# A change to a kernel

A Trainium2 kernel in raw Bass. Each change is traced through the code before it is run; then its result is given, and at the end why.

## The inputs

From the reference program:

~~~python
kernel_name = 'mk_audio_tower_d2_tok_audfeat1024_r4_3ebbc2'
~~~

The reference program's inputs, by name, type and shape:

~~~text
x: float32 [64, 375, 256]
L0_tok_conv_w: float32 [256, 256, 2]
L0_tok_conv_b: float32 [256]
L0_tok_ln_gamma: float32 [256]
L0_tok_ln_beta: float32 [256]
L0_attn_qkv_proj: float32 [768, 256]
L0_attn_qkv_bias: float32 [768]
L0_attn_out_proj: float32 [256, 256]
L0_attn_out_bias: float32 [256]
L0_ffn_w_gate: float32 [704, 256]
L0_ffn_w_up: float32 [704, 256]
L0_ffn_w_down: float32 [256, 704]
L1_attn_omega: float32 [64, 64]
L1_attn_wq: float32 [1024, 256]
L1_attn_wk: float32 [1024, 256]
L1_attn_wv: float32 [1024, 256]
L1_attn_wo: float32 [256, 1024]
L1_attn_bo: float32 [256]
L1_ffn_ln_gamma: float32 [256]
L1_ffn_ln_beta: float32 [256]
L1_ffn_fc1_q: int32 [256, 1024]
L1_ffn_fc1_scales: float32 [2, 1024]
L1_ffn_fc1_bias: float32 [1024]
L1_ffn_fc2_q: int32 [1024, 256]
L1_ffn_fc2_scales: float32 [8, 256]
L1_ffn_fc2_bias: float32 [256]
~~~

## The kernel

This version passes the check below. Parts that the changes do not touch are left out, as marked.

~~~python
import numpy as np
from contextlib import ExitStack
import concourse.bass as bass
from concourse import mybir
fp32 = mybir.dt.float32
fp32r = mybir.dt.float32r
int32 = mybir.dt.int32
ALU = mybir.AluOpType
ACT = mybir.ActivationFunctionType
AX = mybir.AxisListType
BATCH, SEQ, DM = 64, 375, 256
TOK = (SEQ + 1) // 2
EPS = 1e-5
KC = DM // 128
# ... lines 15 to 19 left out
BLOCK = 16
F0C = [(c * 128, min(128, F0 - c * 128)) for c in range((F0 + 127) // 128)]
GROUPS = (F0 + 127) // 128
# ... lines 23 to 38 left out
NT = QT * 128
# ... lines 40 to 47 left out
def wait_for(eng, sem, count, last, per=1):
    if isinstance(count, int):
        count = min(count, last)
        if count <= 0:
            return
    eng.wait_ge(sem, count * per)
class Steps:
    def __init__(self, eng, sem, tile, per):
        self.eng, self.sem, self.base, self.n, self.per = eng, sem, tile * per, 0, per
    def add(self, instruction):
        instruction.then_inc(self.sem, 1)
        self.n += 1
    def wait(self):
        self.eng.wait_ge(self.sem, self.base + self.n)
# ... lines 62 to 64 left out
    def end(self):
        assert self.n == self.per, (self.n, self.per)
# ... lines 67 to 81 stand in the diff
                             small[:rows, k, :nb].unsqueeze(2).broadcast_to([rows, nb, BLOCK]), ALU.mult)
def fp4_round2(dve, st, v, m, out):
    st.add(dve.scalar_tensor_tensor(v, m, MAGIC, v, ALU.max, ALU.subtract))
    st.wait()
    st.add(dve.scalar_tensor_tensor(out, m, MAGIC, v, ALU.max, ALU.subtract))
# ... lines 87 to 104 left out
def layer0(nc, x, conv_w, conv_b, tok_g, tok_b, qkv_w, q_b, k_b, v_b, out_w, out_b, gate_w, up_w, down_w,
           h2_dram, ident, eps, exponent, w1, w1_loaded, wq, wk, wv, wo):
    with ExitStack() as ctx:
        def sb(name, shape, dt=fp32):
            return ctx.enter_context(nc.sbuf_tensor(name, shape, dt))
        def sem(name):
            return ctx.enter_context(nc.semaphore(name))
        conv_sb = sb("conv_sb", [128, 2 * KC, DM])
# ... lines 113 to 124 stand in the diff
        ln1 = sb("ln1", [128, DM])
        ln1T = sb("ln1T", [128, KC, 128])
# ... lines 127 to 137 left out
        ln2 = sb("ln2", [128, DM])
        xq = sb("xq", [128, DM])
        xqT = sb("xqT_hi", [128, KC, 128], fp32r), sb("xqT_lo", [128, KC, 128], fp32r)
# ... lines 141 to 147 stand in the diff
        binade_x, small_x = sb("binade_x", [128, DM]), sb("small_x", [128, 3, DM // BLOCK])
        stats, moments, rstd = sb("stats", [128, 3, 6]), sb("moments", [128, 3, 2]), sb("rstd", [128, 3, 1])
        nbias = sb("nbias", [128, 3, 1])
        psum = [ctx.enter_context(nc.psum_tensor(f"bank{i}", [128, 512], fp32)) for i in range(2)]
        tp, cv = psum
        sc = ctx.enter_context(nc.psum_tensor("sc", [128, 2, 512], fp32))
        pt = ctx.enter_context(nc.psum_tensor("pt", [128, 2, 512], fp32))
# ... lines 155 to 160 stand in the diff
        wraw = {"gate": sb("graw", [128, GROUPS, DM]), "up": sb("uraw", [128, GROUPS, DM]), "down": sb("draw", [128, KC, F0])}
        wflat = {n: t[:].rearrange("p j k -> p (j k)") for n, t in wraw.items()}
        width = {"gate": GROUPS * DM, "up": GROUPS * DM, "down": KC * F0}
        wsmall_t = {n: sb(f"{n}_small", [128, 3, width[n] // BLOCK]) for n in wraw}
# ... lines 165 to 176 stand in the diff
        def exists(t, lag):
            return not isinstance(t, int) or 0 <= t - lag < TILES
        def wait(eng, name, count, per=1):
            wait_for(eng, S[name], count, TILES, per)
        def wait_step(eng, name, tile, per, k):
            if isinstance(tile, int) and not 0 <= tile < TILES:
# ... lines 183 to 185 left out
        def bank_free(eng, t, prior, others):
            for name, tile, per, k in prior + (others if isinstance(t, int) else []):
                wait_step(eng, name, tile, per, k)
# ... lines 189 to 202 left out
        with nc.Block() as block:
# ... lines 204 to 210 stand in the diff
                    wait(sp, "h2_ready", w + 1)
                    for j in range(2):
                        dst = h2_dram[:, bass.ds(2 * w + j, 1), :].rearrange("b a d -> b (a d)")
                        sp.dma_start(dst, h2[par][64 * j:64 * j + 64, :]).then_inc(S[f"h2_stored{par}"], 16)
# ... lines 215 to 219 left out
                def weights(t):
                    if t == 0:
                        sp.dma_start(conv_sb[:], conv_w.rearrange("(c p) n -> p c n", p=128)).then_inc(wconv, 16)
                        load(0, 0)
                        for n, src in (("gate", gate_w), ("up", up_w)):
                            rows = 128 * (GROUPS - 1)
                            sp.dma_start(wraw[n][:, 0:GROUPS - 1, :], src[0:rows, :].rearrange("(j p) k -> p j k", p=128))\
                                .then_inc(W[n]["loaded"], 16)
                            sp.dma_start(wraw[n][0:LAST, GROUPS - 1, :], src[rows:F0, :]).then_inc(W[n]["loaded"], 16)
                            if n == "gate":
                                for dst, v in ((convb_bc, conv_b), (tokg_bc, tok_g), (tokb_bc, tok_b)):
                                    sp.dma_start(dst[:], row_bc(v, 128)).then_inc(wsmall, 16)
                                for dst, v in ((qb_col, q_b), (kb_col, k_b), (vb_col, v_b)):
                                    sp.dma_start(dst[:], v).then_inc(wsmall, 16)
                                for dst, v in ((q_sb, qkv_w[0]), (k_sb, qkv_w[1]), (v_sb, qkv_w[2])):
                                    sp.dma_start(dst[:], v.rearrange("(c p) n -> p c n", p=128)).then_inc(wqkv, 16)
                                sp.dma_start(outw_sb[:], out_w.rearrange("(c p) n -> p c n", p=128)).then_inc(wout, 16)
                                sp.dma_start(outb_bc[:], row_bc(out_b, 128)).then_inc(wout, 16)
                        sp.dma_start(wraw["down"][:], down_w.rearrange("(c p) k -> p c k", p=128)).then_inc(W["down"]["loaded"], 16)
                    if t == 5:
                        for dst, v in (("wq_sb", wq), ("wk_sb", wk), ("wv_sb", wv), ("wo_sb", wo)):
                            sp.dma_start(w1[dst][:], v.rearrange("(c p) n -> p c n", p=128)).then_inc(w1_loaded, 16)
                slots(sp, slot, weights)
                for par in range(2):
                    wait_stored(sp, "h2_stored", TILES - 2 + (TILES + par) % 2, par)
            @block.tensor
            def _(pe):
# ... lines 247 to 251 left out
                def v_product(t):
# ... lines 253 to 259 left out
                                                 start=c == 0, stop=c == KC - 1)
# ... lines 261 to 270 stand in the diff
                              [("attT_copied", t - 3, 1, 1), ("xqT_split", t - 4, 1, 1)])
                    wait(pe, "xq_ready", t - 2)
                    transposes(tp, [(128 * c, xq[:, 128 * c:128 * (c + 1)]) for c in range(KC)], "xq_transposed")
                def scores(t):
                    if isinstance(t, int) and t == 1:
                        pe.wait_ge(wfold, 6 + 2 * KC)
                    wait(pe, "qk_copied", t, QK)
                    wait(pe, "att_step", t - 1, ATT)
                    pe.sem_inc(S["scores_seen"], 1)
# ... lines 280 to 291 left out
                def gate(t, r):
                    if isinstance(t, int) and t == 3 and r == 0:
                        pe.wait_ge(wlow, 8)
# ... lines 295 to 306 left out
                def att_transpose(t):
                    bank_free(pe, t, [("xqT_split", t - 3, 1, 1)],
                              [("ln1T_copied", t - 1, 1, 1), ("attT_copied", t - 3, 1, 1)])
                    wait(pe, "att_step", t - 1, ATT)
                    av = att[:].rearrange("p h d -> p (h d)")
# ... lines 312 to 319 stand in the diff
                    last.then_inc(S["hq_transposed"], 1)
                def outproj(t):
                    bank_free(pe, t, [("y_step", t, YS, 1)], [("h2_ready", t - 5, 1, 1), ("h1_step", t - 3, H1S, 1)])
                    wait(pe, "attT_copied", t - 1)
                    for c in range(KC):
                        last = pe.matmul(cv[:, 0:DM], attT[:, c, :], outw_sb[:, c, :], start=c == 0, stop=c == KC - 1)
# ... lines 326 to 335 stand in the diff
                              [("xqT_split", t - 3, 1, 1), ("ln1T_copied", t - 1, 1, 1)])
                    wait(pe, "ln1_ready", t + 1)
                    transposes(tp, [(128 * c, ln1[:, 128 * c:128 * (c + 1)]) for c in range(KC)], "ln1_transposed")
# ... lines 339 to 345 stand in the diff
                                            P[:, 2 * i:2 * i + 2, :], ident[:])
                    last.then_inc(S["p_transposed"], 1)
                def qk_product(t):
                    if isinstance(t, int) and t == 0:
                        value_bias()
                        pe.wait_ge(wqkv, 16 * 3)
                    bank_free(pe, t, [("hh_step", t - 3, HH, 3)], [("qk_copied", t - 1, QK, QK)])
# ... lines 353 to 359 left out
                def pv_product(t, par):
                    wait(pe, "PT_copied", t)
# ... lines 362 to 409 left out
                def weight_rows(n, c, h):
                    for j in range(3 * h, 3 * h + 3):
                        rows = 128 if j < GROUPS - 1 else LAST
                        o = 128 * (j - 3 * h)
                        last = pe.transpose(pt[:, h, o:o + rows], wraw[n][0:rows, j, 128 * c:128 * (c + 1)],
                                            ident[0:rows, 0:rows])
                    last.then_inc(wtrans, 1)
# ... lines 417 to 423 stand in the diff
                    for c in range(KC):
                        last = pe.matmul(sc[:, 0, 0:DM], vb_wide[:, c, :], outw_sb[:, c, :], start=c == 0, stop=c == KC - 1)
                    last.then_inc(vbias, 1)
                def weight_jobs(n):
                    i = ("gate", "up").index(n)
                    pe.wait_ge(W[n]["ready"], 1)
                    pe.wait_ge(S["PT_copied"], 1)
                    for k in range(2 * KC):
                        if 4 * i + k >= 2:
                            pe.wait_ge(wlow, 4 * i + k - 1)
                        weight_rows(n, k // 2, k % 2)
                def down_jobs():
                    pe.wait_ge(W["down"]["ready"], 1)
                    pe.wait_ge(S["PT_copied"], 3)
# ... lines 438 to 444 stand in the diff
                        last.then_inc(wtrans, 1)
                slots(pe, slot, weights)
            @block.scalar
            def _(act):
                def copy(dst, src, done):
                    act.activation(dst, src, ACT.Copy).then_inc(S[done], 1)
# ... lines 451 to 464 left out
                def h1_copy(t, par):
                    wait_step(act, "h1_step", t - 3, H1S, 1)
                    wait(act, "h2_ready", t - 4)
                    copy(h1b[par][:], h1[par][:], "h1b_ready")
# ... lines 469 to 484 left out
                def att_copy(t):
                    wait(act, "att_transposed", t - 1)
                    wait(act, "outproj_done", t - 2)
                    copy(attT[:], tp[:, 0:256], "attT_copied")
                def exponentials(t):
                    wait(act, "shift_step", t, SHIFT)
                    act.activation(P[:], P[:], ACT.Exp, scale=SCALE0).then_inc(S["probs_ready"], 1)
# ... lines 492 to 499 stand in the diff
                    copy(ln1T[:], tp[:, 0:256], "ln1T_copied")
                    if isinstance(t, int) and t == 0:
                        weight_magnitude("gate")
                def probs_copy(t):
                    wait(act, "p_transposed", t)
                    wait(act, "pv_done", t - 1)
                    copy(PT[:].rearrange("p i t -> p (i t)"), pt[:].rearrange("p a b -> p (a b)"), "PT_copied")
# ... lines 507 to 509 left out
                def hq_magnitude(t):
                    wait(act, "hv_ready", t - 2)
                    wait(act, "hqb_step", t - 3, ROUND2_OPS)
                    magnitude(binade[:], hh[:], "habs_ready")
# ... lines 514 to 519 left out
                def ln0_normalize(t):
                    wait(act, "rs0", t + 1, 4)
                    wait(act, "gb_step", t, 3)
                    wait(act, "ln1_ready", t)
                    normalize(h0[:], y0[:], 0, "ln0")
                def ln1_normalize(t):
                    wait(act, "rs1", t + 1, 4)
                    wait(act, "ln1_transposed", t)
                    normalize(ln1[:], h0[:], 1, "ln1_ready")
                def ln2_normalize(t, par):
# ... lines 530 to 540 stand in the diff
                        down_copy()
                    if exists(t, 3):
# ... lines 543 to 553 left out
                    if isinstance(t, int) and t == 2:
                        weight_high("up")
                    if exists(t, 0):
# ... lines 557 to 572 stand in the diff
                    if isinstance(t, int) and t == 0:
                        weight_magnitude("up")
                    if isinstance(t, int) and t == 2:
                        weight_magnitude("down")
                def weight_magnitude(n):
                    act.wait_ge(W[n]["scaled"], 1)
# ... lines 579 to 584 stand in the diff
                    return slice(384 * h, min(F0, 384 * (h + 1)))
                def weight_high(n):
                    i = ("gate", "up").index(n)
                    for k in range(2 * KC):
# ... lines 589 to 591 left out
                        copy_weight((gate_w0, up_w0)[i][0][:, c, w], pt[:, h, 0:w.stop - w.start])
                def down_copy():
                    for c in range(KC):
                        k = slice(128 * c, 128 * (c + 1))
                        for h in range(2):
# ... lines 597 to 604 stand in the diff
            @block.vector
            def _(dve):
                def row_statistics(st, k, src):
                    st.wait()
                    st.add(dve.bn_stats(stats[:, k, :], src))
                def row_moments(st, k):
                    st.wait_alone(S["stats_seen"])
                    st.add(dve.bn_aggr(moments[:, k, :], stats[:, k, :]))
                    st.end()
                def hq_round(z):
                    wait(dve, "habs_ready", z + 1)
                    wait(dve, "hq_transposed", z)
# ... lines 617 to 619 left out
                def conv_read(t):
                    wait(dve, "conv_done", t + 1)
                    wait(dve, "ln0", t)
                    st = Steps(dve, S["y_step"], t, YS)
# ... lines 624 to 649 left out
                def hq_scales(z):
                    wait(dve, "hq_ready", z)
# ... lines 652 to 655 left out
                def h1_add(y, par):
                    wait(dve, "outproj_done", y + 1)
                    wait(dve, "gb_step", y + 1, 3)
                    wait(dve, "h1b_ready", y - 1)
                    st = Steps(dve, S["h1_step"], y, H1S)
                    st.add(dve.tensor_tensor(h1[par][:], cv[:, 0:DM], h0b[par][:], ALU.add))
                    return st
                def h2_add(w, par):
                    wait(dve, "down_done", w + 1)
# ... lines 665 to 676 stand in the diff
                def xq_round(y, st):
                    wait(dve, "xabs_ready", y + 1)
                    wait(dve, "xq_transposed", y)
                    fp4_round2(dve, st, ln2[:], binade_x[:], xq[:])
                    st.end()
                def att_divide(y):
# ... lines 683 to 686 left out
                    st.add(dve.reciprocal(rden[:], o[:, :, D0]))
                    st.wait()
                    st.add(dve.tensor_tensor(att[:], o[:, :, 0:D0], rden[:].unsqueeze(2).broadcast_to([128, H0, D0]),
                                             ALU.mult))
                    st.end()
                def xq_low(t):
# ... lines 693 to 698 stand in the diff
                    n_st.add(dve.bn_stats(stats[:, 1, :], h0[:]))
                    return n_st
                def slot(t, par):
# ... lines 702 to 706 left out
                    if exists(t, 0):
# ... lines 708 to 723 stand in the diff
                        dve.wait_ge(vbias, 1)
                        dve.tensor_tensor(outb_bc[:], outb_bc[:], sc[:, 0, 0:DM], ALU.add).then_inc(wfold, 1)
                        weight_scales("up", 2)
                        weight_round("gate")
                    if isinstance(t, int) and t == 1:
                        dve.wait_ge(S["rs1"], 4 * 2)
# ... lines 730 to 734 left out
                    if isinstance(t, int) and t == 2:
                        weight_low("up")
                    if exists(t, 3):
                        glu_gate(t - 3, 1)
# ... lines 739 to 748 stand in the diff
                        att_divide(t - 1)
                    if isinstance(t, int) and t == 2:
# ... lines 751 to 764 left out
                def weights(t):
                    if t == 0:
                        for n in ("gate", "up"):
                            dve.memset(wraw[n][LAST:128, GROUPS - 1, :], 0.0).then_inc(wpad, 1)
# ... lines 769 to 776 left out
                        for kk in range(2):
# ... lines 778 to 783 stand in the diff
                        dve.tensor_tensor(rowmask[:], eighths[:, 0:4], eighths[:, 4:8], ALU.add).then_inc(wfold, 1)
                        dve.wait_ge(wfold, 5 + KC)
                        for c in range(KC):
                            dve.tensor_scalar(kb_masked[:, c, :], rowmask[:], kb_col[:, c:c + 1], None, ALU.mult)\
                                .then_inc(wfold, 1)
                        weight_scales("gate", 2)
                def weight_low(n):
                    i = ("gate", "up").index(n)
                    for k in range(2 * KC):
# ... lines 793 to 795 left out
                        hi, lo = (x[:, c, w] for x in (gate_w0, up_w0)[i])
# ... lines 797 to 802 stand in the diff
                def rsqrt(t, k):
                    name = f"rs{k}"
                    pool.tensor_tensor(rstd[:, k, :], moments[:, k, 1:2], eps[:, 0:1], ALU.add).then_inc(S[name], 1)
                    pool.tensor_scalar(nbias[:, k, :], moments[:, k, 0:1], -1.0, None, ALU.mult).then_inc(S[name], 1)
                    pool.wait_ge(S[name], 4 * t + 1)
# ... lines 808 to 813 stand in the diff
                        wait_step(pool, "h1_step", t - 3, H1S, 1)
                        pool.tensor_tensor(h0b[1 - par][:], h0[:], outb_bc[:], ALU.add).then_inc(S["gb_step"], 1)
                    if exists(t, 4):
                        wait(pool, "hqb_step", t - 3, ROUND2_OPS)
                        fp4_scaled(pool, hq[:], hq[:], small, 1, 128, F0).then_inc(S["hq_ready"], 1)
# ... lines 819 to 824 stand in the diff
                        pool.tensor_tensor(h0[:], h0[:], tokb_bc[:], ALU.add).then_inc(S["gb_step"], 1)
                        wait(pool, "st1", t + 1, ST1)
                        rsqrt(t, 1)
                    if isinstance(t, int) and t == 0:
# ... lines 829 to 836 left out
                    if exists(t, 3):
                        wait(pool, "hqa_step", t - 2, SCALE_OPS)
                        fp4_scaled(pool, hh[:], hh[:], small, 2, 128, F0).then_inc(S["hv_ready"], 1)
                    if exists(t, 2):
                        wait(pool, "xq_step", t - 1, XQ)
                        fp4_scaled(pool, xq[:], xq[:], small_x, 1, 128, DM).then_inc(S["xq_ready"], 1)
                def weight_scaled(n):
                    pool.wait_ge(W[n]["scales"], SCALE_OPS)
                    fp4_scaled(pool, wflat[n], wflat[n], wsmall_t[n], 2, 128, width[n]).then_inc(W[n]["scaled"], 1)
                def weight_values(n):
                    pool.wait_ge(W[n]["round"], ROUND2_OPS)
                    fp4_scaled(pool, wflat[n], wflat[n], wsmall_t[n], 1, 128, width[n]).then_inc(W[n]["ready"], 1)
                def weights(t):
                    if t == 0:
# ... lines 851 to 860 left out
                                           pattern=[[-D0, 8]], channel_multiplier=1).then_inc(wconst, 1)
# ... lines 862 to 867 stand in the diff
                        pool.wait_ge(wfold, 6 + 2 * KC)
# ... lines 869 to 871 left out
def product3(pe, out, lhs, rhs, start, stop):
    pe.matmul(out, lhs[0], rhs[1], start=start, stop=False)
    pe.matmul(out, lhs[1], rhs[0], start=False, stop=False)
    return pe.matmul(out, lhs[0], rhs[0], start=False, stop=stop)
def layer1(nc, omega, bo, ln_g, ln_b, fc1_q, fc1_s, fc1_b, fc2_q, fc2_s, fc2_b, h2_dram, out, ident, eps, exponent,
           w1, w1_memory, w1_loaded):
    GCH = SLOTS * CH
    with ExitStack() as ctx:
        def sb(name, shape, dt=fp32):
            return ctx.enter_context(nc.sbuf_tensor(name, shape, dt))
        def split(name, shape):
            return sb(name + "_hi", shape, fp32r), sb(name + "_lo", shape, fp32r)
        def sem(name):
            return ctx.enter_context(nc.semaphore(name))
# ... lines 886 to 896 left out
        cload, cconst, cstep, csplit = sem("cload"), sem("cconst"), sem("cstep"), sem("csplit")
        czero = sem("czero")
        q1_loaded, q2_loaded, s2_loaded = sem("q1_loaded"), sem("q2_loaded"), sem("s2_loaded")
        with ExitStack() as tmp:
# ... lines 901 to 905 left out
            with nc.Block() as block:
                @block.sync
                def _(sp):
                    sp.dma_start(q1[:], fc1_q.rearrange("(c p) n -> p c n", p=GROUP)).then_inc(q1_loaded, 16)
                    sp.dma_start(q2[:], fc2_q.rearrange("(c p) n -> p c n", p=GROUP)).then_inc(q2_loaded, 16)
                    sp.dma_start(w2[:].rearrange("p c n -> p (c n)"),
                                 row_bc(fc2_s.rearrange("c n -> (c n)"), 128)).then_inc(s2_loaded, 16)
                    for dst, src in ((bo_bc, bo), (lng_bc, ln_g), (lnb_bc, ln_b), (fc2b_bc, fc2_b)):
                        sp.dma_start(dst[:], row_bc(src, 128)).then_inc(cload, 16)
                    sp.dma_start(fc1b[:], fc1_b).then_inc(cload, 16)
                    sp.dma_start(fc1s[:], fc1_s).then_inc(cload, 16)
                    sp.wait_ge(cconst, 1)
                    for h in range(2):
                        p = slice(64 * h, 64 * h + 64)
                        sp.dma_start(omega2[p, p], omega).then_inc(cload, 16)
# ... lines 921 to 944 left out
                def _(act):
                    def high(dst, src):
                        act.activation(dst, src, ACT.Copy).then_inc(csplit, 1)
# ... lines 948 to 957 left out
                def _(dve):
                    def low(dst, src, hi, n):
                        dve.wait_ge(csplit, n)
                        dve.tensor_tensor(dst[:], src, hi[:].bitcast(fp32), ALU.subtract).then_inc(cstep, 1)
# ... lines 962 to 970 left out
                    dve.tensor_scalar(fc1_w[:], q1[:], -128.0, None, ALU.add).then_inc(cstep, 1)
# ... lines 972 to 975 left out
                    dve.scalar_tensor_tensor(w2[:], q2[:], -128.0, w2[:], ALU.add, ALU.mult).then_inc(cstep, 1)
# ... lines 977 to 987 left out
        xT, hT = split("xT1", [128, KC, NT]), split("hT", [128, KC, NT])
# ... lines 989 to 1002 left out
        S = {n: sem(n) for n in (
# ... lines 1004 to 1013 left out
        def wait(eng, name, slot_count, per=1):
            wait_for(eng, S[name], slot_count, SLOTS, per)
# ... lines 1016 to 1040 left out
        def run_place(table, s, c, n, par, lag=0):
# ... lines 1042 to 1049 left out
        with nc.Block() as block:
            @block.sync
            def _(sp):
                def step(s, c, par):
                    if c == 1 and has_slot(s + 1):
                        wait(sp, "xn_ready", s + 1, QT)
                        wait(sp, "h3_start", s + 1)
# ... lines 1057 to 1062 left out
                    if c == 2 and has_slot(s - 3):
                        wait(sp, "out_ready", s - 2, 8)
# ... lines 1065 to 1071 left out
                for par in range(2):
                    sp.wait_ge(S[f"out_stored{par}"], 48 * ((SLOTS + 1 - par) // 2))
            @block.tensor
            def _(pe):
                read = [[], []]
                def bank_free(i):
                    for name, count in read[i]:
                        pe.wait_ge(S[name], count)
                    read[i].clear()
                def c1_qk(s, c, g):
                    if c == 0:
                        wait(pe, "xT_lo", s + 1, KC)
# ... lines 1084 to 1099 left out
                def c3_scores(g, b):
# ... lines 1101 to 1103 left out
                    pe.sem_inc(S["scores_seen"], 1)
# ... lines 1105 to 1224 left out
            def _(act):
                def copy(dst, src, done):
                    act.activation(dst, src, ACT.Copy).then_inc(S[done], 1)
# ... lines 1228 to 1298 left out
            def _(dve):
                def low(dst, src, hi, done):
                    dve.tensor_tensor(dst, src, hi.bitcast(fp32), ALU.subtract).then_inc(S[done], 1)
# ... lines 1302 to 1330 left out
                def xn_transpose(s):
                    for k in range(KC):
                        dve.wait_ge(S["xT_hi"], s * 2 + (k + 1))
# ... lines 1334 to 1338 left out
                def add_rows(s, j, dst, ready, added):
                    if j > 0:
                        dve.wait_ge(S[added], s * 8 + 2 * j)
                    for i, q in enumerate((slice(0, 2), slice(2, 3))):
                        dve.wait_ge(S[ready], s * 8 + (2 * j + (i + 1)))
                        d = dst[:, q, :].rearrange("p q d -> p (q d)")
                        dve.tensor_tensor(d, A_flat[:, DM * q.start:DM * q.stop], d, ALU.add).then_inc(S[added], 1)
# ... lines 1346 to 1353 left out
                def fc1(s, f):
                    dve.wait_ge(S["fc1_done"], s * (2 * FC) + (2 * f + 2))
                    dve.wait_ge(S[f"pre_step{f % 2}"], s * 8 + (2 * (f // 2) + 1))
                    dve.scalar_tensor_tensor(pre[f % 2][:], A[:, 1, 0:NT], fc1s[:, FC + f:FC + f + 1], pre[f % 2][:],
                                             ALU.mult, ALU.add).then_inc(S[f"pre_step{f % 2}"], 1)
                def fc1_y(s, f):
                    dve.wait_ge(S["tanh_done"], s * FC + (f + 1))
                    y = tanh_y[f % 2][:]
                    dve.scalar_tensor_tensor(y, y, 1.0, pre[f % 2][:], ALU.add, ALU.mult).then_inc(S["y_ready"], 1)
                def statistics(s, k, src, name):
# ... lines 1364 to 1366 left out
                    st.wait_alone(S["stats_seen"])
# ... lines 1368 to 1370 left out
                def normalize(s, k, dst, src, name):
                    for q in range(QT):
                        dve.tensor_scalar(dst[:, q, :], src[:, q, :], moments[:, k, q, 0:1], rstd[:, k, q:q + 1],
                                          ALU.subtract, ALU.mult).then_inc(S[name], 1)
# ... lines 1375 to 1506 left out
~~~

## The check

Each version is built for the chip and then run in the instruction-level simulator with its race detector on. The run must end, and the outputs must be finite and agree with the reference within bounds. A version can fail by a data race, a semaphore race, a deadlock, NaN or inf, wrong values, a read of memory that it has not written, or a refusal by the build. The simulator fills memory that was never written with NaN and refuses most reads of bytes that still belong to an earlier tile.

## Change 1, to the kernel above

~~~diff
--- before.py
+++ after.py
@@ -67,15 +67,19 @@
 def blocks(ap):
     return ap.rearrange("p (b k) -> p b k", k=BLOCK)
 SCALE_OPS, ROUND2_OPS = 4, 2
-def fp4_scales(dve, st, x, small, rows, width, gain=1.0):
+def fp4_amax(dve, st, x, small, rows, width):
+    st.add(dve.tensor_reduce(small[:rows, 0, :width // BLOCK], blocks(x), AX.X, ALU.max, apply_absolute_value=True))
+def fp4_inverse(dve, st, small, rows, width, gain=1.0):
     amax, scale, inv = (small[:rows, k, :width // BLOCK] for k in range(3))
-    st.add(dve.tensor_reduce(amax, blocks(x), AX.X, ALU.max, apply_absolute_value=True))
     st.wait()
     st.add(dve.tensor_scalar(scale, amax, 1.0 / (6.0 * gain), 1e-12, ALU.mult, ALU.max))
     st.wait()
     st.add(dve.tensor_scalar(inv, scale, gain * NUDGE, None, ALU.mult))
     st.wait()
     st.add(dve.reciprocal(inv, inv))
+def fp4_scales(dve, st, x, small, rows, width, gain=1.0):
+    fp4_amax(dve, st, x, small, rows, width)
+    fp4_inverse(dve, st, small, rows, width, gain)
 def fp4_scaled(eng, out, x, small, k, rows, width):
     nb = width // BLOCK
     return eng.tensor_tensor(blocks(out), blocks(x),
@@ -113,12 +117,14 @@
         q_sb, k_sb, v_sb = (sb(n, [128, KC, DM]) for n in ("q_sb", "k_sb", "v_sb"))
         outw_sb = sb("outw_sb", [128, KC, DM])
         gate_w0, up_w0 = (tuple(sb(f"{n}_{p}", [128, KC, F0], fp32r) for p in ("hi", "lo")) for n in ("gate", "up"))
-        down_sb = sb("down_sb", [128, len(F0C), DM])
+        down_w0 = tuple(sb(f"down_{p}", [128, len(F0C), DM], fp32r) for p in ("hi", "lo"))
         convb_bc, tokg_bc, tokb_bc, outb_bc = (sb(n, [128, DM]) for n in ("convb_bc", "tokg_bc", "tokb_bc", "outb_bc"))
         qb_col, kb_col, vb_col = (sb(n, [128, KC]) for n in ("qb_col", "kb_col", "vb_col"))
         vb_wide = sb("vb_wide", [128, KC, 128])
         eighths, rowmask, kb_masked = sb("eighths", [128, 8]), sb("rowmask", [128, 4]), sb("kb_masked", [128, KC, 4])
+        conv_w0 = tuple(sb(f"conv_{p}", [128, 2 * KC, DM], fp32r) for p in ("hi", "lo"))
         xT = [sb(f"xT{i}", [128, 2 * KC, 128]) for i in range(2)]
+        xTs = sb("xT_hi", [128, 2 * KC, 128], fp32r), sb("xT_lo", [128, 2 * KC, 128], fp32r)
         y0 = sb("y0", [128, DM])
         h0 = sb("h0", [128, DM])
         h0b = [sb(f"h0b{i}", [128, DM]) for i in range(2)]
@@ -141,7 +147,7 @@
         tanh_g = sb("tanh_g", [128, GW])
         hh = sb("hh", [128, F0])
         hq = sb("hq", [128, F0])
-        hqT = sb("hqT", [128, len(F0C), 128])
+        hqT = tuple(sb(f"hqT_{p}", [128, len(F0C), 128], fp32r) for p in ("hi", "lo"))
         h2 = [sb(f"h2_{i}", [128, DM]) for i in range(2)]
         binade = sb("binade", [128, F0])
         small = sb("small", [128, 3, 128])
@@ -155,6 +161,7 @@
         gu = ctx.enter_context(nc.psum_tensor("gu", [128, 2, 512], fp32))
         wconv, wsmall, wqkv, wout = sem("wconv"), sem("wsmall"), sem("wqkv"), sem("wout")
         wconst, vones, wfold, vbias = sem("wconst"), sem("vones"), sem("wfold"), sem("vbias")
+        wconv_hi, wconv_lo = sem("wconv_hi"), sem("wconv_lo")
         wpad, wtrans, whigh, wlow, wdown = sem("wpad"), sem("wtrans"), sem("whigh"), sem("wlow"), sem("wdown")
         W = {n: {k: sem(f"{n}_{k}") for k in ("loaded", "scales", "scaled", "abs", "round", "ready")}
              for n in ("gate", "up", "down")}
@@ -165,12 +172,12 @@
         wmag = {n: sb(f"{n}_mag", [128, width[n]]) for n in wraw}
         LAST = F0 - 128 * (GROUPS - 1)
         S = {n: sem(n) for n in (
-            "stats_seen", "scores_seen", "rs0", "rs1", "rs2", "x_loaded0", "x_loaded1", "conv_done", "y_step", "ln0", "gb_step", "st1",
+            "stats_seen", "scores_seen", "rs0", "rs1", "rs2", "x_loaded0", "x_loaded1", "x_high", "x_low", "conv_done", "y_step", "ln0", "gb_step", "st1",
             "ln1_ready", "ln1_transposed", "ln1T_copied", "qk_done", "v_done", "qk_copied", "vblk_ready",
             "scores_done", "shift_step", "probs_ready", "p_transposed", "PT_copied", "pv_done", "att_step",
             "att_transposed", "attT_copied", "outproj_done", "h1_step", "h1b_ready", "ln2_ready", "xq_step", "xabs_ready", "xq_ready",
             "xq_transposed", "xqT_copied", "xqT_split", "gate_done", "up_done", "tanh_done", "hh_step", "hqa_step", "hv_ready", "habs_ready", "hqb_step",
-            "hq_ready", "hq_transposed", "hqT_copied", "down_done", "h2_ready", "h2_stored0", "h2_stored1")}
+            "hq_ready", "hq_transposed", "hqT_copied", "hqT_split", "down_done", "h2_ready", "h2_stored0", "h2_stored1")}
         QK, YS, H1S, ST1, HH, SHIFT, ATT = KC + 4 * KC, 3, 3, 2, 4, 2, 2
         XM = SCALE_OPS + 1
         XQ = XM + ROUND2_OPS
@@ -204,7 +211,7 @@
             @block.sync
             def _(sp):
                 def load(t, par):
-                    wait(sp, "conv_done", t - 1)
+                    wait(sp, "x_low", t - 1)
                     sp.dma_start(xT[par][:].rearrange("p c t -> p (c t)"), x[bass.ds(t * 128, 128), :])\
                         .then_inc(S[f"x_loaded{par}"], 16)
                 def store(w, par):
@@ -261,10 +268,10 @@
                     last.then_inc(S["v_done"], 1)
                 def conv(t, par):
                     bank_free(pe, t, [("h2_ready", t - 5, 1, 1)], [("h1_step", t - 3, H1S, 1), ("y_step", t - 1, YS, 1)])
-                    pe.wait_ge(S[f"x_loaded{par}"], t * 8 + (16 - 8 * par))
+                    wait(pe, "x_low", t + 1)
                     for c in range(2 * KC):
-                        last = pe.matmul(cv[:, 0:DM], xT[par][:, c, :], conv_sb[:, c, :], start=c == 0,
-                                         stop=c == 2 * KC - 1)
+                        last = product3(pe, cv[:, 0:DM], [x[:, c, :] for x in xTs], [w[:, c, :] for w in conv_w0],
+                                        c == 0, c == 2 * KC - 1)
                     last.then_inc(S["conv_done"], 1)
                 def xq_transpose(t):
                     bank_free(pe, t, [("ln1T_copied", t - 1, 1, 1)],
@@ -312,8 +319,8 @@
                     transposes(tp, [(128 * c, av[:, 128 * c:128 * (c + 1)]) for c in range(KC)], "att_transposed")
                 def hq_transpose(t):
                     if isinstance(t, int) and t == 4:
-                        pe.wait_ge(wdown, 6)
-                    bank_free(pe, t, [("PT_copied", t - 2, 1, 1)], [("hqT_copied", t - 5, 2, 2)])
+                        pe.wait_ge(wlow, 8 + 6)
+                    bank_free(pe, t, [("PT_copied", t - 2, 1, 1)], [("hqT_split", t - 5, 2, 2)])
                     wait(pe, "hq_ready", t - 3)
                     for f, (o, w) in enumerate(F0C):
                         last = pe.transpose(pt[0:w, f // 4, 128 * (f % 4):128 * (f % 4 + 1)], hq[:, o:o + w], ident[:])
@@ -326,10 +333,10 @@
                     last.then_inc(S["outproj_done"], 1)
                 def down(t):
                     bank_free(pe, t, [("h1_step", t - 2, H1S, 1)], [("y_step", t, YS, 1), ("h2_ready", t - 5, 1, 1)])
-                    wait(pe, "hqT_copied", t - 3, 2)
+                    wait(pe, "hqT_split", t - 3, 2)
                     for f, (o, w) in enumerate(F0C):
-                        last = pe.matmul(cv[:, 0:DM], hqT[0:w, f, :], down_sb[0:w, f, :], start=f == 0,
-                                         stop=f == len(F0C) - 1)
+                        last = product3(pe, cv[:, 0:DM], [x[0:w, f, :] for x in hqT], [x[0:w, f, :] for x in down_w0],
+                                        f == 0, f == len(F0C) - 1)
                     last.then_inc(S["down_done"], 1)
                 def ln1_transpose(t):
                     bank_free(pe, t, [("attT_copied", t - 2, 1, 1)],
@@ -339,7 +346,7 @@
                 def p_transpose(t):
                     if isinstance(t, int) and t == 2:
                         pe.wait_ge(wlow, 8)
-                    bank_free(pe, t, [("hqT_copied", t - 4, 2, 2)], [("PT_copied", t - 2, 1, 1)])
+                    bank_free(pe, t, [("hqT_split", t - 4, 2, 2)], [("PT_copied", t - 2, 1, 1)])
                     wait(pe, "probs_ready", t)
                     for i in range(PAIRS):
                         last = pe.transpose(pt[:, i // 4, 128 * (i % 4):128 * (i % 4 + 1)],
@@ -417,7 +424,7 @@
                 def weights(t):
                     if t == 0:
                         pe.wait_ge(vones, 8)
-                        pe.wait_ge(wfold, 4)
+                        pe.wait_ge(wconv_lo, 1)
                 def value_bias():
                     pe.wait_ge(wfold, 4 + KC)
                     pe.wait_ge(wout, 32)
@@ -438,7 +445,7 @@
                     for k in range(2 * KC):
                         c, h = k // 2, k % 2
                         if k >= 2:
-                            pe.wait_ge(wdown, 2 * c - 1 if h == 0 else 3 * c)
+                            pe.wait_ge(wlow, 8 + (2 * c - 1 if h == 0 else 3 * c))
                         for f, (b, w) in list(enumerate(F0C))[3 * h:3 * h + 3]:
                             last = pe.transpose(pt[0:w, h, 128 * (f - 3 * h):128 * (f - 3 * h + 1)],
                                                 wraw["down"][:, c, b:b + w], ident[:])
@@ -492,8 +499,9 @@
                 def hq_copy(t):
                     wait(act, "hq_transposed", t - 3)
                     wait(act, "down_done", t - 4)
-                    copy(hqT[:, 0:5, :], pt[:].rearrange("p a b -> p (a b)")[:, 0:640], "hqT_copied")
-                    copy(hqT[0:64, 5, :], pt[0:64, 1, 128:256], "hqT_copied")
+                    copy(hqT[0][:, 0:5, :], pt[:].rearrange("p a b -> p (a b)")[:, 0:640].rearrange("p (f t) -> p f t", t=128),
+                         "hqT_copied")
+                    copy(hqT[0][0:64, 5, :], pt[0:64, 1, 128:256], "hqT_copied")
                 def ln1_copy(t):
                     wait(act, "ln1_transposed", t + 1)
                     wait(act, "v_done", t)
@@ -530,11 +538,19 @@
                     wait(act, "rs2", t - 1, 4)
                     wait(act, "xq_step", t - 2, XQ)
                     normalize(ln2[:], h1[par][:], 2, "ln2_ready")
+                def x_copy(t, par):
+                    act.wait_ge(S[f"x_loaded{par}"], t * 8 + (16 - 8 * par))
+                    wait(act, "conv_done", t)
+                    copy(xTs[0][:], xT[par][:], "x_high")
                 def slot(t, par):
                     if exists(t, 3):
                         xq_copy(t)
                     if exists(t, 1):
                         v_copy(t, 1 - par)
+                    if exists(t, 3):
+                        h1_copy(t, 1 - par)
+                    if exists(t, -1):
+                        x_copy(t + 1, 1 - par)
                     if isinstance(t, int) and t == 2:
                         weight_high("gate")
                     if isinstance(t, int) and t == 4:
@@ -557,16 +573,14 @@
                         ln1_normalize(t)
                     if exists(t, 2):
                         ln2_normalize(t, par)
-                    if exists(t, 3):
-                        h1_copy(t, 1 - par)
                     if exists(t, 0):
                         ln1_copy(t)
                     if exists(t, 1):
                         probs_copy(t)
+                    if exists(t, 3):
+                        hq_magnitude(t)
                     if exists(t, 2):
                         xq_magnitude(t)
-                    if exists(t, 3):
-                        hq_magnitude(t)
                     if exists(t, 0):
                         k_copy(t)
                         q_copy(t)
@@ -579,6 +593,9 @@
                     act.activation(wmag[n][:], wflat[n], ACT.Abs, scale=SLOPE).then_inc(W[n]["abs"], 1)
                 def weights(t):
                     if t == 0:
+                        x_copy(0, 0)
+                        act.wait_ge(wfold, 4)
+                        act.activation(conv_w0[0][:], conv_sb[:], ACT.Copy).then_inc(wconv_hi, 1)
                         act.wait_ge(wsmall, 16 * 6)
                         act.wait_ge(wfold, 5 + 2 * KC)
                 def split(h):
@@ -597,8 +614,8 @@
                             act.wait_ge(wtrans, 8 + 2 * c + h + 1)
                             o = pt[:, h, 0:384].rearrange("p (f k) -> p f k", k=128)
                             n = 3 - h
-                            act.activation(down_sb[:, 3 * h:3 * h + n, k], o[:, 0:n, :], ACT.Copy).then_inc(wdown, 1)
-                        act.activation(down_sb[0:LAST, 5, k], o[0:LAST, 2, :], ACT.Copy).then_inc(wdown, 1)
+                            act.activation(down_w0[0][:, 3 * h:3 * h + n, k], o[:, 0:n, :], ACT.Copy).then_inc(wdown, 1)
+                        act.activation(down_w0[0][0:LAST, 5, k], o[0:LAST, 2, :], ACT.Copy).then_inc(wdown, 1)
                 def copy_weight(dst, src):
                     act.activation(dst, src, ACT.Copy).then_inc(whigh, 1)
                 slots(act, slot, weights)
@@ -665,12 +682,14 @@
                     wait(dve, "h1b_ready", w + 1)
                     wait_stored(dve, "h2_stored", w - 2, par)
                     dve.tensor_tensor(h2[par][:], cv[:, 0:DM], h1b[par][:], ALU.add).then_inc(S["h2_ready"], 1)
-                def xq_scales(y):
+                def xq_amax(y):
                     wait(dve, "xq_ready", y)
                     wait(dve, "ln2_ready", y + 1)
                     st = Steps(dve, S["xq_step"], y, XQ)
-                    fp4_scales(dve, st, ln2[:], small_x, 128, DM)
+                    fp4_amax(dve, st, ln2[:], small_x, 128, DM)
                     return st
+                def xq_scales(st):
+                    fp4_inverse(dve, st, small_x, 128, DM)
                 def xq_scaled(st):
                     st.wait()
                     st.add(fp4_scaled(dve, ln2[:], ln2[:], small_x, 2, 128, DM))
@@ -693,6 +712,13 @@
                     wait(dve, "xqT_copied", t - 2)
                     dve.tensor_tensor(xqT[1][:], tp[:, 0:256].rearrange("p (c t) -> p c t", c=KC), xqT[0][:].bitcast(fp32),
                                       ALU.subtract).then_inc(S["xqT_split"], 1)
+                def hq_low(t):
+                    wait(dve, "hqT_copied", t - 3, 2)
+                    dve.tensor_tensor(hqT[1][:, 0:5, :],
+                                      pt[:].rearrange("p a b -> p (a b)")[:, 0:640].rearrange("p (f t) -> p f t", t=128),
+                                      hqT[0][:, 0:5, :].bitcast(fp32), ALU.subtract).then_inc(S["hqT_split"], 1)
+                    dve.tensor_tensor(hqT[1][0:64, 5, :], pt[0:64, 1, 128:256], hqT[0][0:64, 5, :].bitcast(fp32),
+                                      ALU.subtract).then_inc(S["hqT_split"], 1)
                 def ln0_statistics(t):
                     n_st = Steps(dve, S["st1"], t, ST1)
                     wait_step(dve, "gb_step", t, 3, 2)
@@ -708,16 +734,21 @@
                         row_moments(y_st, 0)
                     if isinstance(t, int) and t == 2:
                         weight_low("gate")
+                    if isinstance(t, int) and t == 4:
+                        down_low()
                     if exists(t, 1):
                         s_st = score_max(t - 1)
                         score_shift(t - 1, s_st)
                     if exists(t, 3):
                         glu_gate(t - 3, 0)
                         glu_up(t - 3, 0)
+                    if exists(t, 4):
+                        hq_low(t)
+                    if exists(t, 0):
+                        n_st = ln0_statistics(t)
                     if exists(t, 2):
                         h_st = h1_add(t - 2, par)
                     if exists(t, 0):
-                        n_st = ln0_statistics(t)
                         row_moments(n_st, 1)
                     if isinstance(t, int) and t == 0:
                         dve.wait_ge(wout, 32)
@@ -739,10 +770,12 @@
                         glu_up(t - 3, 1)
                         hq_scales(t - 3)
                     if exists(t, 2):
-                        x_st = xq_scales(t - 2)
-                        xq_scaled(x_st)
+                        x_st = xq_amax(t - 2)
                     if exists(t, 4):
                         h2_add(t - 4, par)
+                    if exists(t, 2):
+                        xq_scales(x_st)
+                        xq_scaled(x_st)
                     if exists(t, 2):
                         xq_round(t - 2, x_st)
                     if exists(t, 1):
@@ -778,6 +811,10 @@
                             for c in range(KC):
                                 w = conv_sb[:, kk * KC + c, c * 128:(c + 1) * 128]
                                 dve.scalar_tensor_tensor(w, ident[:], 0.5, w, ALU.mult, ALU.add).then_inc(wfold, 1)
+                        dve.wait_ge(wfold, 4)
+                        dve.wait_ge(wconv_hi, 1)
+                        dve.tensor_tensor(conv_w0[1][:], conv_sb[:], conv_w0[0][:].bitcast(fp32), ALU.subtract)\
+                            .then_inc(wconv_lo, 1)
                         dve.wait_ge(wsmall, 16 * 6)
                         for c in range(KC):
                             dve.tensor_copy(vb_wide[:, c, :], vb_col[:, c:c + 1].broadcast_to([128, 128])).then_inc(wfold, 1)
@@ -797,6 +834,14 @@
                         dve.tensor_tensor(lo, pt[:, h, 0:w.stop - w.start], hi.bitcast(fp32), ALU.subtract).then_inc(wlow, 1)
                 def split(h):
                     return slice(384 * h, min(F0, 384 * (h + 1)))
+                def down_low():
+                    for c in range(KC):
+                        k = slice(128 * c, 128 * (c + 1))
+                        for h, p, g, count in ((0, 128, slice(0, 3), 1), (1, 128, slice(3, 5), 2), (1, LAST, slice(5, 6), 3)):
+                            dve.wait_ge(wdown, 3 * c + count)
+                            hi, lo = (x[0:p, g, k] for x in down_w0)
+                            o = pt[0:p, h, 0:384].rearrange("p (f k) -> p f k", k=128)[:, g.start - 3 * h:g.stop - 3 * h, :]
+                            dve.tensor_tensor(lo, o, hi.bitcast(fp32), ALU.subtract).then_inc(wlow, 1)
                 slots(dve, slot, weights)
             @block.gpsimd
             def _(pool):
@@ -808,6 +853,10 @@
                     pool.tensor_tensor(rstd[:, k, :], rstd[:, k, :], exponent[:, 0:1], ALU.pow).then_inc(S[name], 1)
                     pool.wait_ge(S[name], 4 * t + 3)
                     pool.tensor_tensor(nbias[:, k, :], nbias[:, k, :], rstd[:, k, :], ALU.mult).then_inc(S[name], 1)
+                def x_low(t, par):
+                    wait(pool, "x_high", t + 1)
+                    pool.tensor_tensor(xTs[1][:], xT[par][:], xTs[0][:].bitcast(fp32), ALU.subtract)\
+                        .then_inc(S["x_low"], 1)
                 def slot(t, par):
                     if exists(t, 1):
                         pool.wait_ge(S["gb_step"], 3 * (t - 1) + 2)
@@ -819,6 +868,9 @@
                     if exists(t, 0):
                         wait(pool, "y_step", t + 1, YS)
                         rsqrt(t, 0)
+                    if exists(t, -1):
+                        x_low(t + 1, 1 - par)
+                    if exists(t, 0):
                         wait(pool, "ln0", t + 1)
                         pool.tensor_tensor(h0[:], h0[:], tokg_bc[:], ALU.mult).then_inc(S["gb_step"], 1)
                         pool.wait_ge(S["gb_step"], 3 * t + 1)
@@ -862,6 +914,7 @@
                         pool.wait_ge(wconst, 8)
                         pool.affine_select(out=eighths[:], in_=eighths[:], compare_op=ALU.is_ge, fill=0.0,
                                            base=D0 - 1, pattern=[[D0, 8]], channel_multiplier=-1).then_inc(wconst, 1)
+                        x_low(0, 0)
                         pool.wait_ge(wsmall, 16 * 6)
                     if t == 1:
                         weight_values("gate")
~~~

### Trace

1. Hunks in order.
- `fp4_scales` becomes `fp4_amax` + `fp4_inverse`, same operations.
- `down_sb` becomes the pair `down_w0`; `conv_w0`, `xTs` and the pair `hqT` are added, all fp32r in SBUF.
- Semaphores `wconv_hi`, `wconv_lo`, `x_high`, `x_low`, `hqT_split` are added.
- SP: `load` waits on `x_low`.
- PE: `conv` and `down` use `product3`; the `pt` waits move from `hqT_copied`/`wdown` to `hqT_split`/`wlow`.
- ACT: `x_copy` is added, `h1_copy` moves up, `hq_magnitude` goes ahead of `xq_magnitude`, the high halves go to `down_w0[0]` and `conv_w0[0]`.
- DVE: `hq_low`, `down_low` and the conv low half are added; `ln0_statistics` goes before `h1_add`, and `h2_add` between `xq_amax` and `xq_scales`.
- Pool: `x_low` is added.

2. First x tile. SP `load(0, 0)` has count -1, so `wait_for` returns. ACT `x_copy(0, 0)` waits `x_loaded0` >= 16, writes `xTs[0]`, and `x_high` = 1. Pool `x_low(0, 0)` waits 1 and writes `xTs[1]`; `x_low` = 1. PE `conv(0)` waits `x_low` >= 1. Each byte has a writer before the read.

3. Middle x tile, t = 10. ACT slot 9 runs `x_copy(10, 0)`: `x_loaded0` >= 80+16 = 96, the sixth even load, correct; for t = 11, par 1, the count is 88+8 = 96, also correct. It waits `conv_done` >= 10, so conv(9) has finished reading `xTs[0]`. Could Pool overwrite `xTs[1]` under conv(9)? `x_low` waits `x_high` >= 11, which follows that same conv. Could load(12) overwrite `xT[0]` early? It waits `x_low` >= 11, and Pool's tile 10 subtraction follows ACT's tile 10 copy. Both readers are covered. At t = TILES-1 `exists(t, -1)` is false in the unrolled tail; the range of the dynamic loop is left out.

4. Does early `x_copy(t+1)` close a cycle? It needs conv(t), which needs `x_low` of tile t from Pool slot t-1. It also needs load(t+1), whose own wait is `x_low` >= t. Pool slot t runs `x_low(t+1)` after `rsqrt(t, 0)` and before waiting `ln0`; ACT issues the copy before `ln0_normalize`. No cycle in printed lines. The SP and PE slot bodies are left out; a load placed after a store there, or a conv placed late, would matter, and neither is visible.

5. Conv weights. The fold loop adds 2*KC = 4 to `wfold`; ACT waits 4, writes high, `wconv_hi` = 1; DVE waits it, subtracts, `wconv_lo` = 1; PE waits that in `weights(0)`. ACT depends on DVE only for work DVE issued earlier, so there is no loop. Later `wfold` totals (4 + KC and up) are unchanged.

6. `hq_low` at slot t treats tile t-4 and waits `hqT_copied` >= 2(t-3), both copies of that tile. It reads `pt` flat 0:640 and bank 1 columns 128:256 on partitions 0-63, the same shapes as the copies. `p_transpose(t)` waits `hqT_split` tile t-4 in full before PE writes `pt`. In the tail, `hq_transpose` waits tile t-5 for itself. `down` waits `hqT_split` >= 2(t-3). ACT's next overwrite of `hqT[0]` waits `down_done` t-4, and the low half follows it. One PSUM input per DVE instruction is within the Trainium skill's PSUM rule.

7. `down_low`. ACT increments `wdown` to 3c+1 (bank 0), 3c+2 (bank 1, groups 3 and 4), 3c+3 (group 5). DVE's counts match, and the slices 0:2 and 2:3 of `o` fit. PE, c = 1: h = 0 waits `wlow` >= 8+1 = 9, the low half of c = 0 bank 0; h = 1 waits 11, after all three. `hq_transpose` at t = 4 waits 14 = 8+6. The counts are exact.

8. Do ACT and DVE meet in a bank here? After `wdown` 3c+2, DVE reads `pt[0:128, 1, ...]` while ACT may still read `o[0:LAST, 2, :]`, also bank 1, partitions 0-63. Nothing orders the two reads. The Trainium skill's PSUM page says that even reads against reads on one bank and quadrant raise a collision. Neither writes, so the bytes stay right in any order. Whether the detector counts a pair of reads as a conflict is not settled by the printed text; this stays open as the main risk.

9. `down_low` sits after DVE's conv read of slot 4, and `down_copy` after `x_copy(5)`, which needs conv(4). `down_jobs` must then follow conv(4) on PE; its call is left out. The passing `weight_low("gate")` has the same placement in slot 2.

10. DVE reorderings. `ln0_statistics(t)` waits `gb_step` 3t+2; Pool reaches it through ACT `ln0`, without `h1_add(t-2)`. `row_moments` still waits its own `Steps` count. `xq_scales` opens with `st.wait()`, so it sees the amax after `h2_add`. `h2_add(t-4)` needs `down`, which needs `hq_low` and `h1_add`, both issued earlier.

11. ACT moves. `h1_copy(t)` needs `h1_step` of tile t-3 and `h2_ready` t-4, both from DVE slot t-1. `hq_magnitude` needs Pool's `hv_ready`, fed by `hq_scales`, which precedes the xq work; Pool scales hh before xq, so the swap agrees with it.

12. Legality. Pool touches only SBUF in `x_low`. `product3` carries start on its first matmul and stop on its last, 256 columns of fp32, half a bank. `hqT` partitions 64-127 of group 5 are never read, since `down` slices `0:w`. New storage is 8+4+6+3 = 21 KiB per partition; the full total cannot be formed.

13. Forecast: a pass is the likelier result. The riskiest new access is `hq_low` reading `pt`, closed by `wait(dve, "hqT_copied", t - 3, 2)` and the `hqT_split` waits. The unordered bank 1 reads of step 8 rank first among the ways to fail, then a cycle through the unseen slot orders.

Verdict before the run: it passes the check (chance of passing: 69 in 100).

### Result

The version failed with a data race.

~~~text
PsumBankConflict: PSUM bank conflict (core 0): DVE READ(pt) and the earlier Activation READ(pt) both use PSUM bank 5, partitions 0-31, and nothing orders them: the earlier instruction is Activation instruction #108 and engine DVE is only synchronized with Activation instructions through #107.
Prior Instruction I-2433 : ACT Activation out=[dt.float32r@down_hi_set+1280:[[1536, 64], [1, 128]]] in=[dt.float32@pt_set+768:[[1024, 64], [1, 128]], 0, 1, 0] func=ActivationFunctionType.Copy  update:S[wdown]++1
Current Instruction I-3348 : DVE TensorTensor wait:S[wdown]>=2 out=[dt.float32r@down_lo_set+768:[[1536, 128], [256, 2], [1, 128]]] in=[dt.float32@pt_set+512:[[1024, 128], [1, 256]], dt.float32@down_hi_set+768:[[1536, 128], [256, 2], [1, 128]]] op=AluOpType.subtract  update:S[wlow]++1
~~~

## Trying a fix

Step 8 found it: I-2433, Activation #108, reads group 5 in bank 5, while I-3348 waits only `wdown` >= 2, covering #107. The repair can count all three copies; raising the middle count to 3 orders both bank 1 subtractions. No other printed `pt` reader shows this slip.

~~~diff
--- before.py
+++ after.py
@@ -838,5 +838,5 @@
                     for c in range(KC):
                         k = slice(128 * c, 128 * (c + 1))
-                        for h, p, g, count in ((0, 128, slice(0, 3), 1), (1, 128, slice(3, 5), 2), (1, LAST, slice(5, 6), 3)):
+                        for h, p, g, count in ((0, 128, slice(0, 3), 1), (1, 128, slice(3, 5), 3), (1, LAST, slice(5, 6), 3)):
                             dve.wait_ge(wdown, 3 * c + count)
                             hi, lo = (x[0:p, g, k] for x in down_w0)
~~~

`down_low` now waits for 3 and 6 before reading bank 1, so both ACT reads there are done. ACT's next bank 1 copy needs PE transposes that wait `wlow` 11, after DVE's reads. The group 5 copy waits for nothing from DVE beyond what the group 3 and 4 copy already had, so no cycle is added. The left-out slot orders remain the main risk of a second, hidden fault. Chance of passing: 82 in 100.

The patched version passed the check.

The pass confirms that counting all three `wdown` increments before the bank 1 subtractions orders the reported reads; the patched version was not run on a chip. The patch cures the fault. It gives up only the overlap of the groups 3 and 4 subtraction with ACT's group 5 copy. Step 13's worry about unseen slot orders did not come true in this check. The printed lines show no other place to mend.

## Why change 1 failed

The deciding rule, from the Trainium skill's PSUM page, is that two engines need an order on one bank and quadrant even when both only read. The page measured `PSUM_COLLISION` and mostly wrong data for ScalarE reads that overlap VectorE reads, so on a chip these reads could return wrong data if they overlapped. Before the change ACT alone read the down weight's transposes, so no such pair existed.

The trace in hindsight. Step 8 found the exact pair and then let it go: "Neither writes, so the bytes stay right in any order." That sentence is wrong, since the PSUM page it cites says that colliding reads mostly return wrong data. Its next point, whether the detector counts a pair of reads, was open before the run; the result shows that the check counts such a bank conflict as a data race. With the order already shown missing and the page naming the hazard, the forecast should have been a failure.

Step 7's "The counts are exact" holds only for the data that each subtraction needs. Count 2 covers columns 0-255 but not ACT's remaining access to that bank. Step 13 then called `hq_low` the riskiest access, although that one waits for both copies of its tile and is sound.

The recounts of steps 3, 6 and 12 (96; both copies; 8+4+6+3 = 21 KiB) stand. The cycle risk in step 13 did not stop the patched version.

To carry over. When a second engine begins to read a PSUM bank that another engine evacuates in several pieces, check that each of the other's accesses to that bank and quadrant, reads included, is ordered before or after its own read, and not only the piece it needs.
